# A change to a kernel

A Trainium2 kernel in raw Bass. Each change is traced through the code before it is run; then its result is given, and at the end why.

## The inputs

From the reference program:

~~~python
kernel_name = 'mk_hybrid_d1_jaxref_r4_e9aa7d'
~~~

The reference program's inputs, by name, type and shape:

~~~text
L0_attn_a_x: float32 [8, 512, 256]
L0_attn_a_w_qkv: float32 [256, 3072]
L0_attn_a_w_conv: float32 [16, 1, 13, 1]
L0_attn_a_w_fc: float32 [1024, 256]
L0_attn_a_b_fc: float32 [256]
L0_attn_b_Wq: float32 [256, 256]
L0_attn_b_Wk: float32 [256, 256]
L0_attn_b_Wv: float32 [256, 256]
L0_attn_b_Wo: float32 [256, 256]
L0_ffn_v_first: float32 [4, 512, 256]
L0_ffn_capital_shares: float32 [3]
L0_ffn_ln1_w: float32 [256]
L0_ffn_ln1_b: float32 [256]
L0_ffn_ln2_w: float32 [256]
L0_ffn_ln2_b: float32 [256]
L0_ffn_Wr: float32 [256, 256]
L0_ffn_Wv: float32 [256, 256]
L0_ffn_Wo: float32 [256, 256]
L0_ffn_Ws: float32 [256, 256]
L0_ffn_K_rwkv: float32 [2, 256, 1024]
L0_ffn_V_rwkv: float32 [2, 1024, 256]
L0_ffn_conf_rwkv: float32 [2, 256]
L0_ffn_W1: float32 [256, 256]
L0_ffn_W2: float32 [256, 256]
L0_ffn_W3: float32 [256, 256]
L0_ffn_conf_trans: float32 [256]
L0_ffn_w_diff: float32 [256]
L0_ffn_W_aff: float32 [256, 3]
L0_ffn_W_bridge: float32 [256, 256]
~~~

## The kernel

This version passes the check below. Parts that the changes do not touch are left out, as marked.

~~~python
from contextlib import ExitStack
import concourse.bass as bass
import numpy as np
from concourse import mybir
from concourse.alu_op_type import AluOpType as ALU
F32 = mybir.dt.float32
F32R = mybir.dt.float32r
BF16 = mybir.dt.bfloat16
ACT = mybir.ActivationFunctionType
AX_X = mybir.AxisListType.X
MAX_ALL = bass.bass_isa.ReduceOp.max
P = 128
B, T, C = 8, 512, 256
# ... lines 14 to 17 left out
HA, DA, M = 16, 64, 64
LG = T // M
NP = HA // 2
# ... lines 21 to 25 left out
HB, DB = 16, 16
QUAD = 4
EXPERTS = 3
# ... lines 29 to 42 left out
        self.before = list(banks.used)
# ... lines 44 to 58 left out
    def read(self, it, *name):
        b, k = self.place[name]
        return self.banks.bank_free[b], self.before[b] + it * self.each[b] + k + 2
# ... lines 62 to 101 left out
def landmarks(core, la, dram):
    nc, banks, x = core.nc, core.banks, core.x
    with ExitStack() as ctx:
# ... lines 105 to 127 left out
        max_done, exp_done, sum_done, rcp_done, a_done, sums_done = map(
# ... lines 129 to 138 left out
        with nc.Block() as block:
# ... lines 140 to 189 left out
            def _(pool):
# ... lines 191 to 200 left out
                for n, q in enumerate(range(BANDS_DVE, BANDS_EARLY)):
                    la.build_bands(nc.gpsimd, pool, n, q, pool_term, pool_signals)
                for b in range(B):
                    pool.wait_ge(rcp_done, b + 1)
                    nc.gpsimd.tensor_tensor(a[:, b], a[:, b], row_rcp[:, b].unsqueeze(2).to_broadcast([P, NP, M]),
                                            ALU.mult).then_inc(a_done, 1)
# ... lines 207 to 209 left out
            def _(dve):
                with dve.Fori(0, B // WAYS) as it:
# ... lines 212 to 220 left out
                    def normalise(par):
                        dve.wait_ge(rstd_done, it * WAYS + par + 1)
                        core.met(dve, "dve")
                        for t in range(TT):
                            nc.vector.tensor_scalar(
                                xn[:, par, t, :], cols(x, (it * WAYS + par) * XB + t * C, C),
                                mv[:, par, t, 0:1], rstd[:, par, t:t + 1], ALU.subtract, ALU.mult).then_inc(xn_done, 1)
# ... lines 228 to 242 left out
                spread = lambda ap: ap.unsqueeze(2).to_broadcast([P, NP, M])
                for b in range(B + LAG_T + 1):
                    if b < B:
# ... lines 246 to 248 left out
                        nc.vector.tensor_tensor(a[:, b], grid(soft.data("sim", b)), spread(neg_max[:, b]), ALU.add).then_inc(soft.released("sim", b), 1)
                    if 1 <= b <= B:
# ... lines 251 to 254 left out
                        nc.vector.reciprocal(row_rcp[:, c], row_sum[:, c]).then_inc(rcp_done, 1)
# ... lines 256 to 264 left out
                for side in range(2):
                    nc.vector.tensor_reduce(top[:, side:side + 1], sums[:, side].rearrange("p b j -> p (b j)"), AX_X, ALU.max).then_inc(top_done, 1)
                dve.wait_ge(top_all_done, 1)
                nc.vector.tensor_tensor(bound[:], top_all[:, 0:1], top_all[:, 1:2], ALU.mult).then_inc(bound_done, 1)
# ... lines 269 to 318 left out
class AttentionA:
# ... lines 320 to 341 left out
    def build_bands(self, ops, eng, n, q, term, signals):
# ... lines 343 to 348 left out
        ops.tensor_tensor(band, tap(0), diagonal(0), ALU.mult).then_inc(band_done, 1)
        for k in range(1, TAPS):
            eng.wait_ge(band_done, n * BAND_STEPS + k)
            ops.tensor_tensor(term[:], tap(k), diagonal(k), ALU.mult).then_inc(term_done, 1)
# ... lines 353 to 362 left out
def layer_a(core, la, dram):
# ... lines 364 to 366 left out
    with ExitStack() as ctx:
# ... lines 368 to 384 left out
        a_in, at = buf("a_in", [P, NP, M]), buf("at", [P, NP, M])
# ... lines 386 to 390 left out
        names = ("stats_done", "mv_done", "var_done", "rstd_done", "xn_done", "landmarks_loaded", "diag_zeroed", "wide_zeroed", "max1_done",
                 "exp1_done", "sum1_done", "rcp1_done", "probs1_done", "max3_done", "rcp3_done", "bias_added", "term_done", "band_done", "wv_loaded", "wv_hi", "wv_lo", "hi_done", "eyes_done", "a_loaded", "t1_done")
# ... lines 393 to 410 left out
        fills = Fills(banks, [(n, i % 4) for i, n in enumerate(order)] + [(("av3", 0), 4), (("av3", 1), 5), (("y", 0), 4), (("y", 1), 5)], B)
# ... lines 412 to 420 left out
        part_at = {name: i for i, name in enumerate(parts_of)}
        heads = lambda ap: ap.rearrange("p (j m) -> p j m", m=M)
        spread = lambda ap, n: ap.unsqueeze(2).to_broadcast([P, n, M])
# ... lines 424 to 432 left out
        with nc.Block() as block:
# ... lines 434 to 462 left out
            def _(dve):
# ... lines 464 to 472 left out
                def normalise(n):
                    dve.wait_ge(s["rstd_done"], n + 1)
                    core.met(dve, "dve")
                    for t in range(TT):
                        nc.vector.tensor_scalar(xn[:, t, :], cols(x, n * XB + t * C, C), mv[:, t, 0:1], rstd[:, t:t + 1],
                                                ALU.subtract, ALU.mult).then_inc(s["xn_done"], 1)
                def second_part(it, *name):
                    hi, lo = parts_of[name]
                    dve.wait_ge(s["hi_done"], it * len(parts_of) + part_at[name] + 1)
                    core.met(dve, "dve")
                    nc.vector.tensor_tensor(lo, fills.data(*name)[:], hi.bitcast(F32), ALU.subtract).then_inc(fills.released(*name), 1)
                def shift1(it, f):
# ... lines 485 to 490 left out
                    nc.vector.tensor_tensor(heads(probs1[:, t, half * 512:(half + 1) * 512]), scores, spread(neg_max1[:, f], NP),
# ... lines 492 to 506 left out
                def scale3(it, half):
# ... lines 508 to 514 left out
                    nc.vector.tensor_tensor(av3[:, pairs], heads(fills.data("av3", half)[:, 0:HH * M]), spread(rcp3[:, pairs], HH),
                                            ALU.mult).then_inc(fills.released("av3", half), 1)
                def step(fl, it, i):
                    name = INVERSE_STEPS[i]
                    for g in range(GROUPS):
                        if name[0] == "w0":
# ... lines 521 to 523 left out
                            nc.vector.tensor_scalar(wz[:, g, :, 1, :], group(a_in, g), la.inv_bound[:, 0:1], None, ALU.mult)
                    for g in range(GROUPS):
                        if name[0] == "t":
                            dve.wait_ge(*fl.full(it, *name, g))
                            nc.vector.tensor_tensor(t3[:, g], i15[:], single(fl, *name, g), ALU.subtract).then_inc(
                                fl.released(*name, g), 1)
                        elif name[0] == "u":
# ... lines 531 to 533 left out
                            for h in halves:
                                done = nc.vector.scalar_tensor_tensor(out=p_diag[h, g, :, h], in0=single(fl, *name, g)[h], scalar=-0.25,
                                                                      in1=i13[h], op0=ALU.mult, op1=ALU.add)
                            done.then_inc(fl.released(*name, g), 1)
                        elif name in (("wz", RESTORE), ("wz", ITERS - 1)):
                            pass
                        else:
                            dve.wait_ge(*fl.read(it, *name, g))
                            nc.vector.tensor_tensor(t1[:, g], i7[:], wz[:, g, :, 0, :], ALU.subtract).then_inc(s["t1_done"], 1)
                def batch(it, last, mark):
# ... lines 544 to 548 left out
                    for m, name in enumerate(("u", "g")):
# ... lines 550 to 589 left out
                for tile, n in ((i7, 7.0), (i15, 15.0), (i13, 13.0 / 4)):
                    nc.vector.tensor_scalar(tile[:], la.i64[:].unsqueeze(1).to_broadcast([P, GP, M]), n, None, ALU.mult).then_inc(
# ... lines 592 to 597 left out
                nc.vector.tensor_tensor(flat[1], wv_raw, flat[0].bitcast(F32), ALU.subtract).then_inc(s["wv_lo"], 1)
                rounds(dve, batch, step)
            @block.gpsimd
            def _(pool):
# ... lines 602 to 607 left out
                def batch(it, last, mark):
# ... lines 609 to 616 left out
                    for f in range(2 * TT):
# ... lines 618 to 620 left out
                        nc.gpsimd.tensor_tensor(probs, probs, spread(rcp1[:, f], NP), ALU.mult).then_inc(s["probs1_done"], 1)
# ... lines 622 to 624 left out
                for n, q in enumerate(range(BANDS_EARLY, HA // HB_AT)):
# ... lines 626 to 628 left out
            def _(act):
# ... lines 630 to 632 left out
                def first_part(it, *name):
                    act.wait_ge(*fills.full(it, *name))
                    nc.scalar.activation(parts_of[name][0], fills.data(*name)[:], ACT.Copy).then_inc(s["hi_done"], 1)
# ... lines 636 to 644 left out
                def step(fl, it, i):
                    name = INVERSE_STEPS[i]
                    for g in range(GROUPS):
# ... lines 648 to 653 left out
                        elif name == ("wz", RESTORE):
# ... lines 655 to 664 left out
                def batch(it, last, mark):
# ... lines 666 to 668 left out
                    for m, name in enumerate(("u", "g")):
# ... lines 670 to 710 left out
            def _(pe):
# ... lines 712 to 718 left out
                def from_xn(it, name, t, weight):
                    data = begin(it, *name)
                    for n, (k, a, b) in enumerate(steps):
# ... lines 722 to 726 left out
                def values(it, half, mark):
                    for t in range(TT):
# ... lines 729 to 736 left out
                        elif t % 2 == 0:
                            mark(13 + t // 2)
                def scores3(it, j):
                    data = begin(it, "s3", j)
                    for n, (k, a, b) in enumerate(steps):
# ... lines 742 to 772 left out
                def step(fl, it, i):
                    name = INVERSE_STEPS[i]
                    for g in range(GROUPS):
# ... lines 776 to 783 left out
                        elif name[0] == "t":
                            last = products(data, wz[:, g, :, 0, :], t1[:, g])
                        elif name[0] == "u":
                            last = products(data, wz[:, g, :, 0, :], t3[:, g])
                        elif name[0] == "w":
# ... lines 789 to 811 left out
                def batch(it, last, mark):
# ... lines 813 to 874 left out
                    for j in range(1, NP + 1):
# ... lines 876 to 885 left out
                        for t in range(TT):
                            for n, (a, b) in enumerate(PASSES):
# ... lines 888 to 934 left out
def router(core, ff, moe, ctx, dram, x_out):
# ... lines 936 to 956 left out
    top, either, wc, wc_eps, rcp = (buf(n, [P, TT]) for n in ("f_top", "f_either", "f_wc", "f_wc_eps", "f_rcp"))
# ... lines 958 to 982 left out
    piece_at = {name: n for n, name in enumerate(pieces)}
# ... lines 984 to 986 left out
    PREPARED = {
# ... lines 988 to 990 left out
    parts = [p for j in sorted(PREPARED) for p in PREPARED[j]]
    count_to = {}
    for n, (name, _, _) in enumerate(parts):
# ... lines 994 to 1029 left out
    fl = Fills(banks, [(name, n % 8) for n, name in enumerate(order)])
    full, free, read = (lambda *n: fl.full(0, *n)), (lambda *n: fl.free(0, *n)), (lambda *n: fl.read(0, *n))
    with nc.Block() as block:
        @block.sync
        def _(sp):
# ... lines 1035 to 1037 left out
            def load_raw(n):
# ... lines 1039 to 1048 left out
                elif name[0] == "V":
# ... lines 1050 to 1060 left out
            if prepares:
                for n, name in enumerate(("ln1_w", "ln1_b", "ln2_w", "ln2_b")):
# ... lines 1063 to 1068 left out
            else:
                def fetch(name):
                    for part, dst in enumerate(square[name]):
# ... lines 1072 to 1084 left out
            if prepares:
# ... lines 1086 to 1096 left out
                sp.wait_ge(s["w_lo_done"], len(parts))
# ... lines 1098 to 1122 left out
        def _(dve):
            def ready(*waits):
                for wait in waits:
                    dve.wait_ge(*wait)
            def minus_hi(name, hi_sem, count, hi, lo):
                ready((s[hi_sem], count))
                nc.vector.tensor_tensor(lo, fl.data(*name)[:], hi.bitcast(F32), ALU.subtract).then_inc(fl.released(*name), 1)
# ... lines 1130 to 1139 left out
            def normalise(n):
# ... lines 1141 to 1143 left out
                for t in range(TT):
                    nc.vector.tensor_scalar(xq[:, t, :], cols(x, n * XB + t * C, C), mv[:, n % 2, t, 0:1], both[:, n % 2, t:t + 1],
                                            ALU.subtract, ALU.mult).then_inc(s["xq_done"], 1)
# ... lines 1147 to 1149 left out
            def prepare(j):
                for part_name in PREPARED.get(j, []):
                    src, (hi, lo), scale = section(*part_name)
                    ready((s["w_hi_done"], parts.index(part_name) + 1))
                    nc.vector.scalar_tensor_tensor(out=lo, in0=src, scalar=scale, in1=hi.bitcast(F32), op0=ALU.mult,
                                                   op1=ALU.subtract).then_inc(s["w_lo_done"], 1)
# ... lines 1156 to 1161 left out
            def route(n):
                step = 0
                row = hq[:, n % 2]
# ... lines 1165 to 1171 left out
                spread = lambda ap: ap.unsqueeze(2).to_broadcast([P, TT, EXPERTS])
                conf_now = sig[:, :, 0:EXPERTS]
                after(v.tensor_tensor(bids[:], conf_now, shares[:].unsqueeze(1).to_broadcast([P, TT, EXPERTS]), ALU.mult))
                after(v.tensor_tensor(bids[:], bids[:], spread(sig[:, :, 3]), ALU.mult))
                after(v.tensor_tensor(bids[:], bids[:], logits[:, :, 4:7], ALU.add))
                after(v.tensor_reduce(top[:], bids[:], AX_X, ALU.max))
                after(v.tensor_tensor(win[:], bids[:], spread(top[:]), ALU.is_ge))
                after(v.tensor_tensor(win[:, :, 1], win[:, :, 1], win[:, :, 0], ALU.is_gt))
                v.tensor_scalar(up[:], win[:, :, 1], -1.0, 1.0, ALU.mult, ALU.add).then_inc(s["counted"], 1)
                after(v.tensor_tensor(either[:], win[:, :, 0], win[:, :, 1], ALU.max))
                after(v.tensor_tensor(win[:, :, 2], win[:, :, 2], either[:], ALU.is_gt))
                after(v.tensor_tensor(conf[:], win[:], conf_now, ALU.mult))
# ... lines 1184 to 1186 left out
                after(v.tensor_tensor(coef[:], conf[:], spread(rcp[:]), ALU.mult))
                v.tensor_tensor(row[:, :, COEF_COL], coef[:, :, 0], coef[:, :, 1], ALU.add).then_inc(s["position_done"], 1)
                v.tensor_scalar(row[:, :, ID_COL], ids[:], float(n * T), None, ALU.add).then_inc(s["position_done"], 1)
                v.tensor_scalar(left[:], ids[:], -1.0, float(LAST - n * T), ALU.mult, ALU.add).then_inc(s["position_done"], 1)
                ready((s["position_done"], n * 5 + 3), (s["counted"], n * 3 + 1))
                v.scalar_tensor_tensor(out=down_by[:], in0=up[:], scalar=1.0, in1=left[:], op0=ALU.subtract, op1=ALU.mult).then_inc(
                    s["position_done"], 1)
            def place(n):
                ready(full("rank", n), (s["position_done"], n * 5 + 4))
                nc.vector.tensor_tensor(position[:, n], fl.data("rank", n)[:, 0:TT], down_by[:], ALU.subtract).then_inc(s["position_done"], 1)
# ... lines 1197 to 1201 left out
            def add_third(n):
                ready((s["x1_added"], n * 2 + 2))
                for t in range(TT):
# ... lines 1205 to 1207 left out
                    nc.vector.scalar_tensor_tensor(out=xs, in0=fl.data(*bank)[:, t % 2 * C:(t % 2 + 1) * C], scalar=coef[:, t, 2:3], in1=xs,
                                                   op0=ALU.mult, op1=ALU.add).then_inc(s["x_steps"], 1)
# ... lines 1210 to 1213 left out
            for dst, src, value in ((tri, raw_tri, 0.0), (ones, raw_tri, 1.0)):
                if value:
                    done = nc.vector.tensor_scalar(dst[:], src[:], 0.0, value, ALU.mult, ALU.add)
# ... lines 1217 to 1223 left out
            if prepares:
# ... lines 1225 to 1227 left out
                for k in range(CT):
                    nc.vector.tensor_scalar(offsets[:, k, :], core.ident[:], 0.0, norm_of(3, k), ALU.mult, ALU.add).then_inc(
# ... lines 1230 to 1232 left out
            for j in range(B + 1):
                m = j - 1
                if j < B:
# ... lines 1236 to 1238 left out
                    for k in range(CT):
                        ready(full("v", j, k), (s["gate_done"], j * CT + k + 1))
                        nc.vector.scalar_tensor_tensor(out=g[:, k], in0=fl.data("v", j, k)[:], scalar=bias_of("Wv", k), in1=gate[:, k],
                                                       op0=ALU.add, op1=ALU.mult).then_inc(fl.released("v", j, k), 1)
# ... lines 1243 to 1251 left out
                if m >= 0:
# ... lines 1253 to 1255 left out
                    for k in range(CT):
                        ready(full("u", m, k), (s["gate2_done"], m * CT + k + 1))
                        nc.vector.scalar_tensor_tensor(out=gt[:, k], in0=fl.data("u", m, k)[:], scalar=bias_of("W1", k), in1=gate2[:, m % 2, k],
                                                       op0=ALU.add, op1=ALU.mult).then_inc(fl.released("u", m, k), 1)
# ... lines 1260 to 1282 left out
                if j < B:
# ... lines 1284 to 1288 left out
                    for t in range(TT):
                        nc.vector.tensor_scalar(hq[:, j % 2, t, 0:C], x1[:, t, :], mv2[:, t, 0:1], rstd3[:, t:t + 1], ALU.subtract,
                                                ALU.mult).then_inc(s["hq_done"], 1)
# ... lines 1292 to 1295 left out
        def _(pool):
            g_ = nc.gpsimd
            def ready(*waits):
                for wait in waits:
                    pool.wait_ge(*wait)
            def deviations(n):
# ... lines 1302 to 1313 left out
                after(g_.tensor_tensor(nm[:], mv[:, n % 2, :, 0], one, ALU.mult))
                after(g_.tensor_scalar(nmr[:, n % 2], nm[:], -1.0, None, ALU.mult))
                after(g_.tensor_tensor(part[:], mv[:, n % 2, :, 1], one, ALU.mult))
                after(g_.tensor_tensor(part2[:], part[:], one, ALU.mult))
                after(g_.tensor_scalar(var2[:], part2[:], EPS, None, ALU.add))
                after(g_.tensor_tensor(rstd2[:], var2[:], core.neg_half[:], ALU.pow))
                after(g_.tensor_tensor(two, one, rstd2[:], ALU.mult))
            def second_part(src, tile, hi_sem, lo_sem, n):
                for k in range(CT):
                    ready((s[hi_sem], n * CT + k + 1))
                    g_.tensor_tensor(tile[1][:, k], src[:, k], tile[0][:, k].bitcast(F32), ALU.subtract).then_inc(s[lo_sem], 1)
# ... lines 1325 to 1363 left out
        def _(act):
# ... lines 1365 to 1374 left out
            def prepare(j):
                for part_name in PREPARED.get(j, []):
# ... lines 1377 to 1379 left out
                    elif name != "WsW2":
# ... lines 1381 to 1446 left out
        def _(pe):
# ... lines 1448 to 1456 left out
            def to_features(name, weight, src):
                for o in range(CT):
                    data = begin(*name, o)
                    for n, (k, a, b) in enumerate(steps):
# ... lines 1461 to 1463 left out
            def to_tokens(name, src, weight):
                for bank in range(2):
                    data = begin(*name, bank)
                    for t in (2 * bank, 2 * bank + 1):
                        for n, (k, a, b) in enumerate(steps):
# ... lines 1469 to 1493 left out
            for j in range(B + 1):
# ... lines 1495 to 1530 left out
                if m >= 0:
# ... lines 1532 to 1536 left out
                    for n, (k, a, b) in enumerate(steps):
# ... lines 1538 to 1582 left out
def experts(core, ff, moe, ctx, x_out):
# ... lines 1584 to 1608 left out
    full, free, read = (lambda *n: fl.full(0, *n)), (lambda *n: fl.free(0, *n)), (lambda *n: fl.read(0, *n))
    with nc.Block() as block:
# ... lines 1611 to 1632 left out
        def _(dve):
            def ready(*waits):
                for wait in waits:
                    dve.wait_ge(*wait)
# ... lines 1637 to 1642 left out
            def turned_lo(i):
                for k in range(CT):
                    ready((s["hT_hi"], i * CT + k + 1))
                    nc.vector.tensor_tensor(hT[1][:, i % 2, k], fl.data("hT", i, k)[:], hT[0][:, i % 2, k].bitcast(F32),
                                            ALU.subtract).then_inc(fl.released("hT", i, k), 1)
            def deliver(i):
# ... lines 1649 to 1651 left out
                for t in range(TT):
                    ready(full("e", i, t // 2))
                    nc.vector.tensor_scalar(y[:, i % 2, t, :], fl.data("e", i, t // 2)[:, t % 2 * C:(t % 2 + 1) * C], scale[:, i % 3, t:t + 1],
                                            None, ALU.mult).then_inc(s["y_done"], 1)
# ... lines 1656 to 1661 left out
            for q in range(N):
                i, c = q // HT, q % HT
                ready(read("h", q))
                nc.vector.tensor_tensor(sq[:, q % 2], r[:, q % 2], r[:, q % 2], ALU.mult).then_inc(s["square_done"], 1)
                ready((s["square_hi"], q + 1), (s["square_done"], q + 1))
                nc.vector.tensor_tensor(h2[1][:, q % SQ_RING], sq[:, q % 2], h2[0][:, q % SQ_RING].bitcast(F32), ALU.subtract).then_inc(
# ... lines 1668 to 1709 left out
        def _(pe):
# ... lines 1711 to 1721 left out
            def hidden(q):
# ... lines 1723 to 1729 left out
                for n, (k, a, b) in enumerate(steps):
# ... lines 1731 to 1733 left out
            def second(q, expert):
# ... lines 1735 to 1740 left out
                for t in range(TT):
                    for n, (a, b) in enumerate(PASSES):
# ... lines 1743 to 1745 left out
                    if c == HT - 1 and t % 2 == 1:
                        last.then_inc(fl.filled("e", i, t // 2), 1)
            turn(0)
            for q in range(AHEAD):
                hidden(q)
            expert = 0
            for q in range(N):
                i, c = q // HT, q % HT
                if c == 0 and i == 1:
                    expert = 1
                if c == 0 and i >= 2:
                    expert = pe.value_load(ff.flags[0:1, sequence[i]:sequence[i] + 1], min_val=0, max_val=1)
                if q + AHEAD < N:
                    hidden(q + AHEAD)
                second(q, expert)
                if c == 2 and i + 1 < TILES:
                    turn(i + 1)
NQUADS = HB // QUAD
PAIRS_B = HB // 2
PAIRS_H = PAIRS_B // 2
HEADS_H = HB // 2
PAIRS_ALL = B * PAIRS_B
Q_PARTS, K_PARTS_B = (0, 0, 1, 1, 0, 2), (0, 1, 0, 1, 2, 0)
STACK = len(Q_PARTS) * DB
# ... lines 1770 to 1775 stand in the diff
FIRST_SLOT, SLOTS = FRONT["stats"], PAIRS_ALL + PAIRS_B + 1
UNITS = (((0, 3, 0),), ((0, 2, P), (0, 0, 0)), ((1, 3, 0),), ((1, 2, P), (1, 0, 0)), ((0, 1, 0), (1, 1, 2 * P)))
def layer_b(core, moe, dram):
    nc, banks, x = core.nc, core.banks, core.x
    with ExitStack() as ctx:
        sem = core.signals.sem
        buf = lambda name, shape, dtype=F32: sbuf(nc, ctx, name, shape, dtype)
        wq, wk, wv, wo = (buf(n, [P, CT, C]) for n in ("wq_b", "wk_b", "wv_b", "wo_b"))
        cos, sin = buf("cos", [P, T]), buf("sin", [P, T])
        raw_masks = buf("b_raw_masks", [P, 4 * P])
        ident16, masks = buf("ident16", [P, P], BF16), buf("masks16", [P, 2, 2 * P], BF16)
        stats, mv, var1, rstd = buf("b_stats", [P, TT, 6]), buf("b_mv", [P, TT, 2]), buf("b_var", [P, TT]), buf("b_rstd", [P, TT])
        xn, xnT = buf("b_xn", [P, TT, C]), buf("b_xnT", [P, CT, T])
        rotated, swapped = buf("b_rotated", [P, 2, T]), buf("b_swapped", [P, 2, T])
        parts = [buf(f"b_part{c}", [P, 2, T], BF16) for c in range(3)]
        stacked = [[buf(f"b_{side}_stacked{b}", [P, HEADS_H, T], BF16) for b in range(STACK_BUFS)] for side in ("q", "k")]
        neg_max, rest = buf("b_neg_max", [P, 2, TT, HEADS_H]), buf("b_max_rest", [P, TT, HEADS_H])
        max_parts, max_rows = buf("b_max_parts", [P, 2, TT, MAX_PARTS, HEADS_H], BF16), buf("b_max_rows", [P, 2, T], BF16)
        one_rows = buf("b_one_rows", [P, T], BF16)
        v = buf("b_v", [P, 2, TT, HB, 2 * DB])
        probsT = buf("b_probsT", [P, PROBS_RING, len(UNITS), T])
        oT = buf("b_oT", [P, T])
        rcp, att, attT = buf("b_rcp", [P, TT, QUAD]), buf("b_att", [P, TT, C]), buf("b_attT", [P, CT, T])
# ... lines 1799 to 1805 stand in the diff
        stack_loaded = [sem(f"b_stack_loaded{b}") for b in range(STACK_BUFS)]
# ... lines 1807 to 1812 stand in the diff
        def steps_at(slot, offsets):
            return [(n, i) for i, offset in enumerate(offsets) for n in [batch_at(slot, offset)] if n is not None]
        scored = lambda slot: slot + LEAD if 0 <= slot + LEAD < PAIRS_ALL else None
        turned_at = lambda slot: slot if 0 <= slot < PAIRS_ALL else None
        def pv_at(slot):
            quad, later = divmod(slot - 2, 2)
            return (quad, ((0, 1), (2, 3))[later]) if 0 <= quad < B * NQUADS else (None, ())
        def o_at(slot):
            quad, rem = divmod(slot - 4, 2)
            return quad if rem == 0 and 0 <= quad < B * NQUADS else None
        def misc_early(slot):
            fills = [("xT", n, k) for n in [batch_at(slot, FRONT["xT"])] if n is not None for k in range(CT)]
            fills += [("qk", n, i) for n, i in steps_at(slot, FRONT["qk"])]
            fills = [("v", n, k) for n, k in steps_at(slot, FRONT["v"])] + fills
            return fills + [("max", n, f) for n, f in steps_at(slot, FRONT["max"])]
        def misc_late(slot):
            fills = [("o", o_at(slot))] if o_at(slot) is not None else []
            fills += [("attT", n, k) for n in [batch_at(slot, BACK["att"])] if n is not None for k in range(CT)]
            return fills + [("out", n, k) for n, k in steps_at(slot, BACK["out"])]
        order, used = [], {"st": 0, "s": 0, "pv": 0, "misc": 0}
        def add(kind, name):
            homes = {"st": (0, 1, 2), "s": (3, 4), "pv": (5,), "misc": (6, 7)}[kind]
            order.append((name, homes[used[kind] % len(homes)]))
            used[kind] += 1
        for slot in range(FIRST_SLOT, SLOTS):
            for u in range(len(UNITS)):
                if turned_at(slot) is not None:
                    add("st", ("st", slot, u))
                if scored(slot) is not None:
                    add("s", ("s", scored(slot), u))
                if u == 1:
                    for name in misc_early(slot):
                        add("misc", name)
                if u == 2 and 0 in pv_at(slot)[1]:
                    add("pv", ("pv", pv_at(slot)[0]))
                if u == 3:
                    for name in misc_late(slot):
                        add("misc", name)
        fl = Fills(banks, order)
        full, free, read = (lambda *n: fl.full(0, *n)), (lambda *n: fl.free(0, *n)), (lambda *n: fl.read(0, *n))
        half_of = lambda pair: pair // PAIRS_H
        last_unit = len(UNITS) - 1
        with nc.Block() as block:
            @block.sync
            def _(sp):
                def load_x(n):
                    sp.dma_start(cols(x, n * XB, XB).rearrange("p (t c) -> p t c", c=C),
                                 moe.x[n * T:(n + 1) * T, :].rearrange("(t p) c -> p t c", p=P)).then_inc(x_back[n], 16)
                def spread(n, step):
# ... lines 1862 to 1868 stand in the diff
                        sp.wait_ge(*full("st", (half - STACK_BUFS + 1) * PAIRS_H - 1, last_unit))
                    sp.wait_ge(s["parts_stored"], (at + 1) * 48)
                    for row, c in enumerate((Q_PARTS, K_PARTS_B)[side]):
                        sp.dma_start(stacked[side][b][row * DB:(row + 1) * DB, :, :],
                                     parts_out[at, c].rearrange("(h d) t -> d h t", d=DB)).then_inc(stack_loaded[b], 16)
                load_x(0)
                core.clear_last(sp)
                for dst, name in ((wq, "WqT"), (wk, "WkT"), (wv, "WvT"), (wo, "WoT")):
                    sp.dma_start(dst[:], dram[name].rearrange("(k p) n -> p k n", p=P)).then_inc(s["loaded"], 16)
                for dst, name in ((cos, "cos"), (sin, "sin"), (raw_masks, "masks")):
# ... lines 1879 to 1886 stand in the diff
                for b in range(STACK_BUFS):
                    sp.dma_start(stacked[1][b][STACK:STACK + MAX_PARTS, :, :],
                                 max_out[B * 2].rearrange("(c h) t -> c h t", h=HEADS_H)).then_inc(s["rows_loaded"], 16)
                for n in range(B):
                    for step in range(4):
                        if n or step >= 2:
                            spread(n, step)
                sp.wait_ge(s["loaded"], LOADS)
                for n in range(B):
                    sp.wait_ge(x_back[n], 16)
                for b in range(STACK_BUFS):
                    sp.wait_ge(stack_loaded[b], B * 2 // STACK_BUFS * 2 * len(Q_PARTS) * 16)
                    sp.wait_ge(max_loaded[b], B * 2 // STACK_BUFS * 16)
            @block.vector
            def _(dve):
                def ready(*waits):
                    for wait in waits:
                        dve.wait_ge(*wait)
                def statistics(n):
                    ready((x_back[n], 16), (s["xn_done"], n * TT), (s["rstd_done"], n))
                    for t in range(TT):
                        nc.vector.bn_stats(stats[:, t, :], cols(x, n * XB + t * C, C)).then_inc(s["stats_done"], 1)
                    for t in range(TT):
                        ready((s["stats_done"], n * TT + t + 1))
                        nc.vector.bn_aggr(mv[:, t, :], stats[:, t, :]).then_inc(s["mv_done"], 1)
                def normalise(n):
                    ready((s["rstd_done"], n + 1))
                    if n:
                        ready(full("xT", n - 1, CT - 1))
                    for t in range(TT):
                        nc.vector.tensor_scalar(xn[:, t, :], cols(x, n * XB + t * C, C), mv[:, t, 0:1], rstd[:, t:t + 1],
                                                ALU.subtract, ALU.mult).then_inc(s["xn_done"], 1)
# ... lines 1919 to 1929 stand in the diff
                        ready((s["max_split"], (half - 1) * SPLITS))
                    ready(full("s", pair, u))
                    data, head = fl.data("s", pair, u), pair % PAIRS_H * 2
                    if u == last_unit:
                        last = nc.vector.tensor_reduce(neg_max[:, half % 2, 1, head:head + 2], data[:].rearrange("p (h n) -> p h n", h=2), AX_X,
                                                       ALU.max, negate=True)
                    else:
                        for e, t, at in UNITS[u]:
                            last = nc.vector.tensor_reduce(neg_max[:, half % 2, t, head + e:head + e + 1], data[:, at:at + (t + 1) * P], AX_X,
                                                           ALU.max, negate=True)
                    last.then_inc(fl.released("s", pair, u), 1)
                def divide(quad):
                    n, q = divmod(quad, NQUADS)
                    ready(full("o", quad))
                    if q == 0 and n:
                        ready(full("attT", n - 1, CT - 1))
                    if quad:
                        ready((s["att_done"], quad))
                    o = fl.data("o", quad)[:].rearrange("p (t h d) -> p t h d", t=TT, h=QUAD)
                    nc.vector.reciprocal(rcp[:], o[:, :, :, DB]).then_inc(s["rcp_done"], 1)
                    ready((s["rcp_done"], quad + 1))
                    nc.vector.tensor_tensor(
                        att[:, :, q * QUAD * DB:(q + 1) * QUAD * DB].rearrange("p t (h d) -> p t h d", h=QUAD),
                        o[:, :, :, 0:DB], rcp[:].unsqueeze(3).to_broadcast([P, TT, QUAD, DB]), ALU.mult).then_inc(s["att_done"], 1)
                    ready((s["att_done"], quad + 1))
                    dve.sem_inc(fl.released("o", quad), 1)
                def fill_ones():
                    nc.vector.memset(v[:, :, :, :, DB:], 0.0).then_inc(s["ones_done"], 1)
                    nc.vector.memset(one_rows[:], 1.0).then_inc(s["rows_done"], 1)
                    ready((s["ones_done"], 1))
# ... lines 1960 to 1965 stand in the diff
                    for u in range(len(UNITS)):
                        if scored(slot) is not None:
                            maximum(scored(slot), u)
                        if u == 2:
                            for n, step in steps_at(slot, FRONT["qk"]):
                                if n + step == 0:
                                    ready((s["loaded"], LOADS))
                                swap(n, step)
                    if batch_at(slot, FRONT["xn"]) is not None:
                        normalise(batch_at(slot, FRONT["xn"]))
                    if o_at(slot) is not None:
                        divide(o_at(slot))
                    for n, k in steps_at(slot, BACK["out"]):
                        ready(full("out", n, k))
                        xs = cols(x, n * XB + k * 512, 512)
                        nc.vector.tensor_tensor(xs, xs, fl.data("out", n, k)[:], ALU.add).then_inc(fl.released("out", n, k), 1)
            @block.gpsimd
            def _(pool):
                g = nc.gpsimd
                def ready(*waits):
                    for wait in waits:
                        pool.wait_ge(*wait)
                def deviation(n):
                    ready((s["mv_done"], (n + 1) * TT), (s["xn_done"], n * TT))
                    g.tensor_scalar(var1[:], mv[:, :, 1], EPS, None, ALU.add).then_inc(s["var_done"], 1)
                    ready((s["var_done"], n + 1))
                    g.tensor_tensor(rstd[:], var1[:], core.neg_half[:], ALU.pow).then_inc(s["rstd_done"], 1)
                def rotate(n, step):
# ... lines 1994 to 2000 stand in the diff
                    ready((s["hi_done"], at + 1))
                    g.tensor_tensor(rotated[:, at % 2], rotated[:, at % 2], parts[0][:, at % 2], ALU.subtract).then_inc(s["rest_done"], 1)
                    ready((s["mid_done"], at + 1))
                    g.tensor_tensor(parts[2][:, at % 2], rotated[:, at % 2], parts[1][:, at % 2], ALU.subtract).then_inc(s["lo_done"], 1)
                def split_max(n, f):
                    half = n * 2 + f
                    src, out = neg_max[:, half % 2], lambda c: max_parts[:, half % 2, :, c, :]
                    step = 0
                    def after(instruction):
                        nonlocal step
                        step += 1
                        instruction.then_inc(s["max_split"], 1)
                        ready((s["max_split"], half * SPLITS + step))
                    for u in range(last_unit + 1):
                        ready(read("s", (half + 1) * PAIRS_H - 1, u))
                    if half >= 2:
                        ready(full("max", *divmod(half - 2, 2)))
                    after(g.tensor_copy(out(0), src))
                    after(g.tensor_tensor(rest[:], src, out(0), ALU.subtract))
                    after(g.tensor_copy(out(1), rest[:]))
# ... lines 2021 to 2036 stand in the diff
                    act.wait_ge(*full(*name))
                    return nc.scalar.activation(dst, fl.data(*name)[:, 0:size], ACT.Copy).then_inc(fl.released(*name), 1)
                def exponentials(pair, u):
                    ring = pair % PROBS_RING
                    if pair >= PROBS_RING:
                        act.wait_ge(*full("pv", (pair - PROBS_RING) // 2))
                    act.wait_ge(*full("st", pair, u))
                    nc.scalar.activation(probsT[:, ring, u], fl.data("st", pair, u)[:], ACT.Exp, scale=DB ** -0.5).then_inc(
# ... lines 2045 to 2057 stand in the diff
                    if kind == "xT":
                        if n:
                            act.wait_ge(*full("v", n - 1, 1))
                        copy(xnT[:, name[2]], name)
                    if kind == "v":
                        k = name[2]
                        act.wait_ge(*full(*name))
                        if n >= 2:
                            act.wait_ge(*full("pv", (n - 1) * NQUADS - 1))
                        for t in range(2):
                            done = nc.scalar.activation(v[:, n % 2, 2 * k + t, :, 0:DB],
                                                        fl.data(*name)[:, t * C:(t + 1) * C].rearrange("p (h d) -> p h d", d=DB), ACT.Copy)
                        done.then_inc(fl.released(*name), 1)
                    if kind == "max":
                        half = n * 2 + name[2]
                        if half >= 2:
                            act.wait_ge(s["max_stored"], 16 * (half - 1))
                        act.wait_ge(*full(*name))
                        nc.scalar.activation(max_rows[ROWS, half % 2], fl.data(*name)[ROWS, :], ACT.Copy).then_inc(fl.released(*name), 1)
                        act.wait_ge(*read(*name))
                        act.dma_start(max_out[half], max_rows[ROWS, half % 2]).then_inc(s["max_stored"], 16)
                    if kind == "attT":
                        if n:
                            act.wait_ge(*full("out", n - 1, 1))
                        copy(attT[:, name[2]], name)
                def return_max(n, f):
# ... lines 2084 to 2087 left out
                    act.wait_ge(s["max_stored"], 16 * (half + 1))
                    act.dma_start(stacked[0][b][STACK:STACK + MAX_PARTS, :, :],
# ... lines 2090 to 2093 left out
                for slot in range(FIRST_SLOT, SLOTS):
                    for u in range(len(UNITS)):
                        if turned_at(slot) is not None:
                            exponentials(slot, u)
                        if u == 0:
                            for n, f in steps_at(slot - 1, FRONT["max"]):
                                return_max(n, f)
                        if u == 1:
                            for n, step in steps_at(slot - 1, FRONT["qk"]):
# ... lines 2103 to 2106 left out
                        if u == 3:
                            for n, step in steps_at(slot - 1, FRONT["qk"]):
# ... lines 2109 to 2117 left out
            def _(pe):
# ... lines 2119 to 2121 left out
                def scores(pair, u, turned):
# ... lines 2123 to 2132 left out
                    elif len(UNITS[u]) == 1:
# ... lines 2134 to 2139 left out
                    for e, t, at in UNITS[u]:
                        size = (t + 1) * P
                        q, k = stacked[0][b][rows, head + e], stacked[1][b][rows, head + e]
# ... lines 2143 to 2147 left out
                def misc(name):
# ... lines 2149 to 2153 left out
                    if kind in ("qk", "v"):
# ... lines 2155 to 2161 left out
                    if kind == "max":
                        pe.wait_ge(s["max_split"], (n * 2 + name[2] + 1) * SPLITS)
# ... lines 2164 to 2168 left out
                    if kind == "qk":
                        f, side = divmod(name[2], 2)
                        for k in range(CT):
                            last = nc.tensor.matmul(data[:], (wq, wk)[side][:, k, f * P:(f + 1) * P], xnT[:, k], start=k == 0, stop=k == CT - 1)
# ... lines 2173 to 2207 left out
                for slot in range(FIRST_SLOT, SLOTS):
                    for u in range(len(UNITS)):
# ... lines 2210 to 2218 left out
                        if pair is not None:
                            if u == 0 and pair % PAIRS_H == 0:
                                half = half_of(pair)
                                pe.wait_ge(stack_loaded[half % STACK_BUFS], 2 * len(Q_PARTS) * 16 * (half // STACK_BUFS + 1))
# ... lines 2223 to 2245 left out
def shape_constants():
# ... lines 2247 to 2249 left out
    feature = np.arange(P) % DB
    frequency = np.float32(1) / np.float32(10000) ** (np.arange(0, DB, 2, dtype=np.float32) / np.float32(DB))
# ... lines 2252 to 2254 left out
    return {
# ... lines 2256 to 2262 left out
        "sin": (np.sin(angle) * sign).astype(np.float32),
# ... lines 2264 to 2292 left out
~~~

## The check

Each version is built for the chip and then run in the instruction-level simulator with its race detector on. The run must end, and the outputs must be finite and agree with the reference within bounds. A version can fail by a data race, a semaphore race, a deadlock, NaN or inf, wrong values, a read of memory that it has not written, or a refusal by the build. The simulator fills memory that was never written with NaN and refuses most reads of bytes that still belong to an earlier tile.

## Change 1, to the kernel above

~~~diff
--- before.py
+++ after.py
@@ -1770,6 +1770,7 @@
 MAX_PARTS = 3
 STACK_BUFS = 4
 PROBS_RING = 4
+FIRST_KEYS = (0, 1)
 LEAD = 7
 FRONT = {"stats": -15, "xn": -14, "xT": -13, "qk": (-12, -11, -8, -7), "v": (-7, -6), "max": (-2, 2)}
 BACK = {"att": 11, "out": (12, 15)}
@@ -1799,7 +1800,7 @@
         scratch = lambda name, shape: nc.dram_tensor(f"scratch_{name}", shape, BF16, kind="Internal").ap()
         parts_out, max_out = scratch("b_parts", (B * 4, 3, P, T)), scratch("b_max", (B * 2 + 1, MAX_PARTS * HEADS_H, T))
         names = ("loaded", "consts_done", "ones_done", "rows_done", "rows_stored", "rows_loaded", "stats_done", "mv_done", "var_done", "rstd_done", "xn_done", "turn_done", "rot_done",
-                 "hi_done", "rest_done", "mid_done", "lo_done", "parts_stored", "max_split", "max_stored", "rcp_done",
+                 "hi_done", "rest_done", "mid_done", "lo_done", "parts_stored", "max_split", "max_stored", "keys_turned", "keys_rotated", "keys_rest", "keys_split", "rcp_done",
                  "att_done")
         s = {n: sem("b_" + n) for n in names}
         x_back = [sem(f"b_x_back{n}") for n in range(B)]
@@ -1807,6 +1808,8 @@
         max_loaded = [sem(f"b_max_loaded{b}") for b in range(STACK_BUFS)]
         LOADS, CONSTS, ONES = 7 * 16, 2, 2
         SPLITS, ROWS = 5, slice(0, MAX_PARTS * HEADS_H)
+        def by_pool(at):
+            return at + 1 - (at > FIRST_KEYS[1])
         def batch_at(slot, offset):
             n, rem = divmod(slot - offset, PAIRS_B)
             return n if rem == 0 and 0 <= n < B else None
@@ -1862,7 +1865,7 @@
                     f, side = divmod(step, 2)
                     half, at = n * 2 + f, n * 4 + step
                     b = half % STACK_BUFS
-                    sp.wait_ge(s["lo_done"], at + 1)
+                    sp.wait_ge(s["lo_done"], by_pool(at))
                     for c in range(3):
                         sp.dma_start(parts_out[at, c], parts[c][:, at % 2]).then_inc(s["parts_stored"], 16)
                     if half >= STACK_BUFS and side == 0:
@@ -1879,8 +1882,17 @@
                     sp.dma_start(dst[:], dram[name]).then_inc(s["loaded"], 16)
                 for n in range(1, B):
                     load_x(n)
-                spread(0, 0)
-                spread(0, 1)
+                sp.wait_ge(s["lo_done"], 1)
+                for c in range(3):
+                    sp.dma_start(parts_out[0, c], parts[c][:, 0]).then_inc(s["parts_stored"], 16)
+                sp.wait_ge(s["keys_split"], 1)
+                for c in range(3):
+                    sp.dma_start(parts_out[1, c], parts[c][:, 1]).then_inc(s["parts_stored"], 16)
+                sp.wait_ge(s["parts_stored"], 96)
+                for side in range(2):
+                    for row, c in enumerate((Q_PARTS, K_PARTS_B)[side]):
+                        sp.dma_start(stacked[side][0][row * DB:(row + 1) * DB, :, :],
+                                     parts_out[side, c].rearrange("(h d) t -> d h t", d=DB)).then_inc(stack_loaded[0], 16)
                 sp.wait_ge(s["rows_done"], 1)
                 sp.dma_start(max_out[B * 2], one_rows[ROWS, :]).then_inc(s["rows_stored"], 16)
                 sp.wait_ge(s["rows_stored"], 16)
@@ -1919,11 +1931,23 @@
                 def swap(n, step):
                     at = n * 4 + step
                     ready(full("qk", n, step))
-                    if at >= 2:
-                        ready((s["lo_done"], at - 1))
+                    if at == 3:
+                        ready((s["keys_split"], 1))
+                    elif at >= 2:
+                        ready((s["lo_done"], by_pool(at - 2)))
                     nc.vector.tensor_tensor(rotated[:, at % 2], fl.data("qk", n, step)[:], cos[:], ALU.mult)
                     nc.vector.stream_shuffle(swapped[:, at % 2], fl.data("qk", n, step)[:], [i ^ 1 for i in range(32)]).then_inc(
                         fl.released("qk", n, step), 1)
+                def first_keys():
+                    v_ = nc.vector
+                    ready(read("qk", *FIRST_KEYS))
+                    v_.tensor_tensor(swapped[:, 1], swapped[:, 1], sin[:], ALU.mult).then_inc(s["keys_turned"], 1)
+                    ready((s["keys_turned"], 1))
+                    v_.tensor_tensor(rotated[:, 1], rotated[:, 1], swapped[:, 1], ALU.add).then_inc(s["keys_rotated"], 1)
+                    ready((s["hi_done"], 2))
+                    v_.tensor_tensor(rotated[:, 1], rotated[:, 1], parts[0][:, 1], ALU.subtract).then_inc(s["keys_rest"], 1)
+                    ready((s["mid_done"], 2))
+                    v_.tensor_tensor(parts[2][:, 1], rotated[:, 1], parts[1][:, 1], ALU.subtract).then_inc(s["keys_split"], 1)
                 def maximum(pair, u):
                     half = half_of(pair)
                     if u == 0 and pair % PAIRS_H == 0 and half >= 2:
@@ -1960,6 +1984,7 @@
                     nc.vector.memset(v[:, :, :, :, DB:DB + 1], 1.0).then_inc(s["ones_done"], 1)
                 for slot in range(FIRST_SLOT, SLOTS):
                     if slot == FRONT["qk"][1] + 1:
+                        first_keys()
                         fill_ones()
                     if batch_at(slot, FRONT["stats"]) is not None:
                         statistics(batch_at(slot, FRONT["stats"]))
@@ -1994,7 +2019,9 @@
                     at = n * 4 + step
                     ready(read("qk", n, step))
                     g.tensor_tensor(swapped[:, at % 2], swapped[:, at % 2], sin[:], ALU.mult).then_inc(s["turn_done"], 1)
-                    ready((s["turn_done"], at + 1))
+                    ready((s["turn_done"], by_pool(at)))
+                    if at == 3:
+                        ready((s["keys_split"], 1))
                     g.tensor_tensor(rotated[:, at % 2], rotated[:, at % 2], swapped[:, at % 2], ALU.add).then_inc(s["rot_done"], 1)
                 def split_rest(n, step):
                     at = n * 4 + step
@@ -2021,16 +2048,18 @@
                     after(g.tensor_tensor(rest[:], rest[:], out(1), ALU.subtract))
                     after(g.tensor_copy(out(2), rest[:]))
                 for slot in range(FIRST_SLOT, SLOTS):
+                    for n, f in steps_at(slot + 1, FRONT["max"]):
+                        split_max(n, f)
                     if batch_at(slot, FRONT["stats"]) is not None:
                         deviation(batch_at(slot, FRONT["stats"]))
                     for n, step in steps_at(slot - 1, FRONT["qk"]):
-                        split_rest(n, step)
+                        if (n, step) != FIRST_KEYS:
+                            split_rest(n, step)
                     for n, step in steps_at(slot, FRONT["qk"]):
                         if n + step == 0:
                             ready((s["loaded"], LOADS))
-                        rotate(n, step)
-                    for n, f in steps_at(slot + 1, FRONT["max"]):
-                        split_max(n, f)
+                        if (n, step) != FIRST_KEYS:
+                            rotate(n, step)
             @block.scalar
             def _(act):
                 def copy(dst, name, size=T):
@@ -2045,13 +2074,13 @@
                         fl.released("st", pair, u), 1)
                 def high(n, step):
                     at = n * 4 + step
-                    act.wait_ge(s["rot_done"], at + 1)
+                    act.wait_ge(*((s["keys_rotated"], 1) if (n, step) == FIRST_KEYS else (s["rot_done"], by_pool(at))))
                     if at >= 2:
                         act.wait_ge(s["parts_stored"], (at - 1) * 48)
                     nc.scalar.activation(parts[0][:, at % 2], rotated[:, at % 2], ACT.Copy).then_inc(s["hi_done"], 1)
                 def middle(n, step):
                     at = n * 4 + step
-                    act.wait_ge(s["rest_done"], at + 1)
+                    act.wait_ge(*((s["keys_rest"], 1) if (n, step) == FIRST_KEYS else (s["rest_done"], by_pool(at))))
                     nc.scalar.activation(parts[1][:, at % 2], rotated[:, at % 2], ACT.Copy).then_inc(s["mid_done"], 1)
                 def take(name):
                     kind, n = name[0], name[1]
~~~

### Trace

1. The hunks in order.
 - New constant `FIRST_KEYS = (0, 1)`, batch 0 step 1, so `at` = 1.
 - Four semaphores: `keys_turned`, `keys_rotated`, `keys_rest`, `keys_split`.
 - `by_pool(at)` renumbers counts that the pool used to reach at `at + 1`.
 - `spread` waits `lo_done` at `by_pool(at)`.
 - The two calls `spread(0, 0)` and `spread(0, 1)` become inline DMAs on `parts_stored` and `stack_loaded[0]`, with one wait at 96.
 - `swap` gets new waits. `first_keys` on the vector engine touches `swapped[:, 1]`, `rotated[:, 1]`, `parts[2][:, 1]`, and is called at slot -10.
 - Pool: `rotate` and `split_rest` skip step (0, 1), `at == 3` waits `keys_split`, and `split_max` moves to the top of its slot.
 - ACT: `high` and `middle` wait on the new semaphores for (0, 1).

2. Are the renumbered counts right? `by_pool` gives 1 for `at` = 0, 2 for 2, 3 for 3 and 4 for 4. The pool runs `at` = 0, 2, 3, 4 and so on, so `turn_done`, `rot_done`, `rest_done` and `lo_done` reach exactly 1, 2, 3, 4 at those steps. `hi_done` and `mid_done` are incremented by ACT for every step, so the pool's `s["hi_done"], at + 1` and the vector engine's `hi_done` 2 and `mid_done` 2 remain correct. The counts close.

3. Does `first_keys` run its chain safely? The `swap` for (0, 1) is at slot -11 (u == 2); `first_keys` at slot -10 begins with `ready(read("qk", *FIRST_KEYS))`, the shuffle's release, and the multiply into `rotated` sits before that shuffle on the same queue. `sin` is covered by `ready((s["loaded"], LOADS))` at (0, 0) on the same engine. The multiply increments `keys_turned`, waited before the add; the add increments `keys_rotated`, on which ACT's `high` waits. The in-place subtraction waits `hi_done` 2, `middle` waits `keys_rest`, and the last subtraction waits `mid_done` 2. The Trainium skill warns that a same-engine read after write on VectorE needs a semaphore; each link here has one. The two-input operations have SBUF operands starting at partition 0, and a bf16 output to SBUF is not the narrow PSUM write that the skill warns about.

4. Does slot -10 hang? ACT's `high` and `middle` for (0, 1) come from `steps_at(slot - 1, ...)`, also slot -10, after those of (0, 0) at slot -11. Those need pool `rot_done` 1 and `rest_done` 1, produced at slots -12 and -11 without `first_keys`. `fill_ones` follows `first_keys`; the sync queue reaches `rows_done` only after `keys_split`, the same order. No cycle appears.

5. Are buffers of parity 1 reused safely? `swap` at `at` = 3 waits `keys_split` 1, which follows `hi_done` 2 and `mid_done` 2, so every reader of `rotated[:, 1]` and `swapped[:, 1]` has ended. At `at` = 5 it waits `lo_done` 3, pool step 3. For `at` = 3 the pool also waits `keys_split`, so its later write to `parts[2][:, 1]` follows the vector engine's. These close.

6. Can the moved `split_max` deadlock? `max` offsets -2 and 2 put it at slots -3 + 8n and 1 + 8n. At slot -3 it waits `read("s", 3, u)`; `scored(slot)` is slot + 7, so pair 3 is scored at slot -4. At slot 1 it waits pair 7, from slot 0. The vector engine's `swap` at slot 0, `at` = 4 + 2 = 6, waits `lo_done` `by_pool(4)` = 4, reached at pool slot -3. `maximum` for pair 8 at slot 1 waits `max_split` 5, also from slot -3. ACT's `middle` for (1, 0) at slot -3 now follows `split_max`, whose inputs come from slot -4 on the vector queue. For half 2 at slot 5 the `full("max", 0, 0)` fill belongs to slot -2. The last trips keep the same spacing. No printed wait reaches forward.

7. What replaces the two `spread` calls? Formerly each call issued three stores and then ran `sp.wait_ge(s["parts_stored"], (at + 1) * 48)`. For `at` = 0 that is 48, so the stores of `at` = 1 were issued only after all three of `at` = 0 had landed. The new code runs:
 - `sp.wait_ge(s["lo_done"], 1)`, three stores of `parts[c][:, 0]`, each adding 16;
 - `sp.wait_ge(s["keys_split"], 1)`, three stores of `parts[c][:, 1]`, each adding 16;
 - `sp.wait_ge(s["parts_stored"], 96)`.
 The wait at 48 is gone. Six stores can be in flight on one semaphore.

8. Who else waits on `parts_stored`? ACT's `high` has `if at >= 2: act.wait_ge(s["parts_stored"], (at - 1) * 48)`. For `at` = 2 this is 48 and must mean that the `at` = 0 stores are finished, because the next line writes `parts[0][:, 0]`. Does anything else order it? ACT first waits `rot_done` 2, from pool `rotate(0, 2)`, which needs the vector engine's `swap(0, 2)` at slot -8, behind `first_keys`. `swap(0, 2)` waits `lo_done` 1, meaning the pool's split is finished, not that the DMAs read it. `keys_split` 1 is therefore already reached, so the `at` = 1 stores may be issued when ACT waits.

9. Can the `at` = 1 increments fill the 48? Suppose two stores of `at` = 0 have ended (32), 15 of the 16 DMA engines have finished their part of the third (15), and one of those engines has also finished its part of an `at` = 1 store (1): the value is 48 while the third `at` = 0 store is unfinished. Other partial increments mix in the same way. Does the common sync queue prevent this? The Trainium skill's DMA page says completion is not FIFO per issuing engine, and that a wait can pass early when two DMAs in flight share a semaphore. So the queue does not close the question. The wait at 48 can be met by different increments, and behind it the write to `parts[0][:, 0]` is unordered with the store's read.

10. The remaining waits on this semaphore: the sync queue's 96 is the total of all stores issued. `high` at `at` = 3 waits 96, and `spread(0, 2)` issues only after 96, so that value has one set of sources. From `spread(0, 2)` on, the 144, 192 and later waits separate the groups again. `stack_loaded[0]` gets twelve increments of 16, and the tensor engine waits `2 * len(Q_PARTS) * 16` = 192, a total. Only the 48 is ambiguous.

11. Weighing: arithmetic counts, slot order and the new vector chain hold. The fault is the dropped wait between two groups on `parts_stored`, with ACT still using the intermediate value. It does not depend on values; with typical timing the data may come out right, since the first group is issued well before, but the ordering is missing on paper. The forecast is a semaphore race at ACT's wait for 48, with the consequent data race on `parts[0][:, 0]` second. A pass would need the checker to treat DMAs of one queue as completing in order.

Verdict before the run: it fails with a semaphore race (chance of passing: 17 in 100).

### Result

The version failed with a semaphore race.

~~~text
SemaphoreRace: Activation (I-14205) waits for semaphore $178 b_parts_stored >= 48, which can be met by SP (I-11902) (incremented it to 16), SP (I-11903) (incremented it to 32), SP (I-11904) (incremented it to 48) and also by SP (I-11906) (incremented it to 64), SP (I-11907) (incremented it to 80), SP (I-11908) (incremented it to 96): on hardware the wait may pass after either.
~~~

## Trying a fix

Steps 7 to 9 found this: ACT's `high` at `at` = 2 waits `b_parts_stored` >= 48. SP I-11902 to I-11904 are the `at` = 0 stores; I-11906 to I-11908 are those of `at` = 1. SP must wait for 48 between the groups, as `spread` did.

~~~diff
--- before.py
+++ after.py
@@ -1886,4 +1886,5 @@
                 for c in range(3):
                     sp.dma_start(parts_out[0, c], parts[c][:, 0]).then_inc(s["parts_stored"], 16)
+                sp.wait_ge(s["parts_stored"], 48)
                 sp.wait_ge(s["keys_split"], 1)
                 for c in range(3):
~~~

The second group's increments now follow all three that make 48, so ACT's wait has one set of sources and its rewrite of parity 0 follows the stores' reads. The first three stores need only `lo_done` 1, so the new wait closes no cycle. The waits for 96 and 144 and the total of 192 on `stack_loaded[0]` stay unchanged. The remaining risk is a second fault in the moved `split_max` or in left-out lines. Chance of passing: 90 in 100.

The patched version passed the check.

The pass confirms the missing wait, and that neither the moved `split_max` nor a left-out line hid a second fault from the check; the patched version was not run on a chip. The patch cures the fault. It gives up the overlap in which the `at` = 1 stores could be in flight beside those of `at` = 0. The single wait before both groups' loads stays.

## Why change 1 failed

An intermediate count proves a set of stores finished when each increment that it does not count is ordered after those that it counts, or after the wait itself. Here the increments of the `at` = 1 stores were ordered after neither. In the kernel before the change, `sp.wait_ge(s["parts_stored"], (at + 1) * 48)` at `at` = 0 gave that order.

A chip could be harmed (not run): the Trainium skill's DMA page says completion is not FIFO per issuing engine and that a shared semaphore can let a wait pass early, so ACT could overwrite bytes that a store still reads.

The trace in hindsight. The forecast before the run was right. Steps 7 to 9 decided it.

Recounted: `by_pool` gives 1, 2, 3, 4 for `at` = 0, 2, 3, 4; six stores of 16 make 96; twelve loads make 192.

The pool's `keys_split` wait at `at` = 3, which step 5 cites, adds no order: the pool's `read("qk", 0, 3)` follows the vector engine's `swap` at `at` = 3, which already waits for it. Steps 3 and 4 leaned partly on left-out lines for ACT's place for `high` and `middle`; the patched version leaves that vector chain as it was and passes. The race on `parts[0][:, 0]` named second would be the consequence; the message does not report it.

To carry over. When a helper that stores and then waits is unrolled so that two groups of DMAs are issued before one wait, check every wait for an intermediate count of that semaphore. Such a count tells which stores have landed if the second group's increments are ordered after the first group's, as by a wait between the groups, or after the wait for the count. Otherwise wait for the total or give each group its own semaphore.
